# A change to a kernel

A Trainium2 kernel in raw Bass for eight cores. Each change is traced through the code before it is run; then its result is given, and at the end why.

## The inputs

From the reference program:

~~~python
kernel_name = 'mk_macaron_d2_jaxref_r4_1ac6cd'
~~~

The reference program's inputs, by name, type and shape, before any split over the cores:

~~~text
L0_attn_x: float32 [2, 2048, 256]
L0_attn_norm1_w: float32 [256]
L0_attn_norm2_w: float32 [256]
L0_attn_in_proj_w: float32 [1280, 256]
L0_attn_out_proj_w: float32 [256, 256]
L0_attn_fc_w: float32 [1024, 256]
L0_attn_proj_w: float32 [256, 1024]
L0_ffn_gamma: float32 [256]
L0_ffn_beta: float32 [256]
L0_ffn_w_q: float32 [2048, 256]
L0_ffn_keys: float32 [8, 64, 2, 128]
L0_ffn_key_in: float32 [4096, 256]
L0_ffn_key_out: float32 [4096, 256]
L1_attn_wq: float32 [16, 256, 16]
L1_attn_bq: float32 [16, 1, 16]
L1_attn_wk: float32 [16, 256, 16]
L1_attn_bk: float32 [16, 1, 16]
L1_attn_wv: float32 [16, 256, 16]
L1_attn_bv: float32 [16, 1, 16]
L1_attn_wo: float32 [256, 256]
L1_attn_bo: float32 [256]
L1_ffn_gate_W: float32 [256, 8]
L1_ffn_gate_b: float32 [8]
L1_ffn_expert_W: float32 [8, 256, 256]
L1_ffn_expert_b: float32 [8, 256]
~~~

## The kernel

This version passes the check below. Parts that the changes do not touch are left out, as marked.

~~~python
from contextlib import ExitStack
import numpy as np
import concourse.bass as bass
from concourse import mybir
F32 = mybir.dt.float32
F16 = mybir.dt.float16
BF16 = mybir.dt.bfloat16
U32 = mybir.dt.uint32
U16 = mybir.dt.uint16
ALU = mybir.AluOpType
ACT = mybir.ActivationFunctionType
AX_X = mybir.AxisListType.X
P = 128
D = 256
DH = D // P
LN_EPS = 1e-5
def wait_count(eng, sem, count):
    if count > 0:
        eng.wait_ge(sem, count)
# ... lines 20 to 38 left out
    def sem(self, name):
        self.sems.append(self.nc.alloc_semaphore(name=f"{self.name}_{name}"))
        return self.sems[-1]
# ... lines 42 to 53 left out
def row_statistics(c, st, NT, mean, rstd, var_eps=None, x=None, x_in=None):
# ... lines 55 to 84 left out
    def root(act):
        act.wait_ge(var_ready, 1)
        act.activation(w[0][:], w[1][:], ACT.Sqrt).then_inc(root_ready, 1)
# ... lines 88 to 97 left out
def peer_ffn(nc, name, x, st, ident, ident16, NALL, NT, w, yT_dram, keys_dram, x_in=None):
    gamma, beta, w_q, keysT, key_inT, key_out = w
    H, K, NK, KD = 8, 8, 64, 128
    NE = NK * NK
    NJ = NE // P
    JG = 4
# ... lines 104 to 107 left out
    NB = 4
    MQ = P // 2 // NB
    WS = 4096.0
    KS = 64.0
# ... lines 112 to 115 left out
    with Chip(nc, name) as c:
# ... lines 117 to 134 left out
        with Chip(nc, name + "a") as a:
# ... lines 136 to 155 left out
            w_in, gb_in = a.sem("w_in"), a.sem("gb_in")
# ... lines 157 to 176 left out
            def loads(sp):
# ... lines 178 to 180 left out
                sp.dma_start(wq[:], w_q.rearrange("(r k) d -> k r d", k=KD)).then_inc(w_in, 16)
                sp.dma_start(kT[:], keysT).then_inc(w_in, 16)
# ... lines 183 to 185 left out
            with nc.Block() as block:
# ... lines 187 to 274 left out
                def _(pe):
# ... lines 276 to 283 left out
                    def fold(n):
                        hd, half = n // 2, n % 2
                        if n == 0:
                            pe.wait_ge(w_in, 32)
# ... lines 288 to 307 left out
                def _(act):
# ... lines 309 to 324 left out
                    for n, pairs in enumerate(FOLDS):
                        pairs_of(act, FOLDS[n - 1] if n else 2, pairs, yT_pair)
                        act.wait_ge(folded, n + 1)
                        act.activation(wc[:, n // 2, (n % 2) * 512:(n % 2 + 1) * 512], psW[:, n % 2, :],
                                       ACT.Copy).then_inc(fold_copied, 1)
                    pairs_of(act, FOLDS[-1], PAIRS, yT_pair)
                    act.wait_ge(var_ready, 1)
                    act.activation(rt[:], rv[:], ACT.Sqrt).then_inc(root_ready, 1)
# ... lines 333 to 341 left out
        with Chip(nc, name + "b") as b:
# ... lines 343 to 387 left out
            consts = b.sem("consts")
# ... lines 389 to 403 left out
            def before(t, g, back):
                return divmod(NG * t + g - back, NG)
            with nc.Block() as block:
                @block.gpsimd
                def _(pool):
                    pool.iota(iota8[:], [[1, K], [0, 2 * HK]], base=0, channel_multiplier=0)
                    pool.iota(iota128[:], [[1, P]], base=0, channel_multiplier=0,
                              allow_small_or_imprecise_dtypes=True).then_inc(consts, 1)
                    def step(t, i, k=None):
                        for g in range(NG):
                            for i in splits(t, g):
                                pool.wait_ge(out_high, i + 1)
                                pool.tensor_tensor(piece_of(keyout, 1, i), G[:, i % RING, :], piece_of(keyout, 0, i),
                                                   ALU.subtract).then_inc(out_low, 1)
# ... lines 418 to 442 left out
                def _(pe):
                    PASSES = ((0, 0), (0, 1), (1, 0))
                    def experts(t, g, k, i):
# ... lines 446 to 450 left out
                        for j in range(JG):
                            for h in range(DH):
                                at = h * NE + (g * JG + j) * P
# ... lines 454 to 458 left out
                    def subtract(t, g):
# ... lines 460 to 529 left out
                def _(act):
                    def split_high(t, g):
                        for i in splits(t, g):
                            act.wait_ge(out_in[i % RING], 16 * (i // RING + 1))
                            act.activation(piece_of(keyout, 0, i), G[:, i % RING, :], ACT.Copy, scale=KS)
                            act.activation(G[:, i % RING, :], G[:, i % RING, :], ACT.Copy, scale=KS).then_inc(out_high, 1)
                    def high(t, g):
                        act.wait_ge(prod_ready, NG * t + g + 1)
                        wait_count(act, prod_used, NG * t + g - RING + 1)
                        act.activation(GP[:, g % RING, 0, :], bank(t, g), ACT.Copy).then_inc(high_ready, 1)
                    def low(t, g):
                        act.wait_ge(rest_ready, NG * t + g + 1)
                        act.activation(GP[:, g % RING, 1, :], bank(t, g), ACT.Copy).then_inc(parts_ready, 1)
                    def step(t, i, k=None):
                        k = t % 2 if k is None else k
                        u = t + LEAD
                        for g in range(NG):
# ... lines 547 to 568 left out
                            if g == 3 and has(t + 3):
# ... lines 570 to 572 left out
                                act.activation(turned[:, H:2 * H, :], topi[:, H:2 * H, :], ACT.Copy).then_inc(topf_ready, 1)
                            if g % 2 == 1 and has(t + 1):
# ... lines 575 to 579 left out
                                act.activation(dst, src, ACT.Copy, scale=PS / WS).then_inc(A_ready, 1)
                            if g == 6 and has(t + 3):
                                act.wait_ge(expo_ready, t + 4)
                                act.activation(ex[:], expo[:], ACT.Exp, scale=1 / KS).then_inc(ex_ready, 1)
                            if g in (4, 6) and has(u):
# ... lines 585 to 587 left out
                                act.activation(sim[:, half * 512:(half + 1) * 512], psS[:], ACT.Copy).then_inc(sim_copied, 1)
# ... lines 589 to 593 left out
                def _(dve):
# ... lines 595 to 602 left out
                    def factors(u, h, stage, k):
# ... lines 604 to 606 left out
                        def count(width):
# ... lines 608 to 623 left out
                    def picks(u, g):
# ... lines 625 to 640 left out
                        elif g == 3:
                            dve.drain()
                            dve.tensor_tensor(expo[:], best[:], best[:, 0:1, :].broadcast_to([P, K, H]),
                                              ALU.subtract).then_inc(expo_ready, 1)
# ... lines 645 to 716 left out
                    dve.wait_ge(consts, 1)
# ... lines 718 to 721 left out
def moe_ffn(nc, name, x, st, ident, NT, w, tokens=None, x_stored=None):
# ... lines 723 to 725 left out
    KS = 512.0
# ... lines 727 to 730 left out
    with Chip(nc, name) as c:
# ... lines 732 to 759 left out
        w_in, consts = c.sem("w_in"), c.sem("consts")
        y_ready, turned, turn_copied = c.sem("y_ready"), c.sem("turned"), c.sem("turn_copied")
        w_high, w_split, parts_ready = c.sem("w_high"), c.sem("w_split"), c.sem("parts_ready")
# ... lines 763 to 780 left out
        def loads(sp):
            sp.dma_start(gw[:], gate_w.rearrange("(h p) e -> p h e", p=P)).then_inc(w_in, 16)
            sp.dma_start(gb[:], gate_b.rearrange("(e a) -> e a", a=1)).then_inc(w_in, 16)
            sp.dma_start(eb[:], expert_b).then_inc(w_in, 16)
            for h in range(DH):
                sp.dma_start(ew[:, h, :].rearrange("p (e f) -> p e f", e=E),
                             expert_w.rearrange("e (h p) f -> h p e f", p=P)[h]).then_inc(w_in, 16)
        _, statistics, root = row_statistics(c, st, NT, mean, rstd)
        with nc.Block() as block:
            @block.gpsimd
            def _(pool):
                pool.iota(iota[:], [[1, E]], base=0, channel_multiplier=0).then_inc(consts, 1)
                def step(n, k):
                    for half in range(2 if has(n + 1) else 0):
                        pool.wait_ge(turn_copied, turns_before(n + 1) + half + 1)
                        tiles = slice(2 * half, 2 * half + 2)
                        pool.tensor_tensor(yTp[:, 1 - k, 1, tiles, :, :], yT[:, 1 - k, tiles, :, :],
                                           yTp[:, 1 - k, 0, tiles, :, :], ALU.subtract).then_inc(parts_ready, 1)
# ... lines 799 to 811 left out
            def _(pe):
# ... lines 813 to 827 left out
                def bias(n, half):
# ... lines 829 to 834 left out
                def logits(n, k):
                    if n == 0:
                        pe.wait_ge(w_in, 16 * (3 + DH))
# ... lines 838 to 879 left out
            def _(act):
# ... lines 881 to 892 left out
                def step(n, k):
# ... lines 894 to 896 left out
                    if n == -1:
                        act.wait_ge(w_in, 16 * (3 + DH))
                        for h in range(DH):
                            act.activation(ewp[:, 0, h, :], ew[:, h, :], ACT.Copy, scale=KS).then_inc(w_high, 1)
                    if has(n):
                        copy_comb(n)
                    if has(n + 1):
                        act.wait_ge(gate_done, n + 2)
                        wait_count(act, logits_done, n + 1)
                        act.activation(lgT[:], psL[0:E, :], ACT.Identity, bias=gb[:]).then_inc(gate_copied, 1)
# ... lines 907 to 910 left out
            def _(dve):
                statistics(dve)
                def normalise(n):
                    wait_count(dve, turned, turns_before(n - 1) + 2 if n > 0 else 0)
                    for a in range(GT):
                        t = GT * n + a
                        ins = dve.tensor_scalar(y[:, a, :], tile_of(x, t), mean[:, one(t)], rstd[:, one(t)],
                                                ALU.subtract, ALU.mult)
                    ins.then_inc(y_ready, 1)
# ... lines 920 to 978 left out
                dve.wait_ge(consts, 1)
                def step(n, k):
                    if n == -1:
                        normalise(0)
                        for h in range(DH):
                            dve.wait_ge(w_high, h + 1)
                            dve.scalar_tensor_tensor(out=ewp[:, 1, h, :], in0=ew[:, h, :], scalar=KS, in1=ewp[:, 0, h, :],
                                                     op0=ALU.mult, op1=ALU.subtract).then_inc(w_split, 1)
                        dve.tensor_scalar(eb[:], eb[:], KS, None, ALU.mult).then_inc(w_split, 1)
                    for u in range(DUOS):
# ... lines 989 to 994 left out
                        if u == 3 and has(n + 2):
                            normalise(n + 2)
# ... lines 997 to 1013 left out
def recurrent_block(nc, name, x, st, ident, NT, SEQ, w):
    norm1, norm2, in_projT, out_projT, fcT, projT = w
# ... lines 1016 to 1018 left out
    SEG = GT * P
    NS = NT // GT
    PARTS = 5
    F = fcT.shape[2]
    MF = F // P
    KS = 512.0
# ... lines 1025 to 1027 left out
    with Chip(nc, name) as c:
        mean, rstd, var_eps = c.sb("mean", [P, NT]), c.sb("rstd", [P, NT]), c.sb("var_eps", [P, NT])
        hid = c.sb("hid", [P, MF, SEG])
        odd = c.sb("odd", [P, PARTS * DH * SEG])
        assert MF * D == DH * F and 2 * DH * F <= MF * SEG and D <= SEG
        flat_hid = hid[:].rearrange("p m n -> p (m n)")
        wi = odd[:, 0:DH * PARTS * D].rearrange("p (h n) -> p h n", h=DH)
        wf = flat_hid[:, 0:DH * F].rearrange("p (h n) -> p h n", h=DH)
        wp = flat_hid[:, DH * F:2 * DH * F].rearrange("p (m n) -> p m n", m=MF)
        wo = c.sb("wo", [P, DH, D])
        wip = c.sb("wip", [P, 2, DH, PARTS * D], F16)
        wfp = c.sb("wfp", [P, 2, DH, F], F16)
        wpp = c.sb("wpp", [P, 2, MF, D], F16)
        n1, n2 = c.sb("n1", [P, DH]), c.sb("n2", [P, DH])
        scale1 = c.sb("scale1", [P, NT])
        t1, t2, t3 = c.sb("t1", [P, NT]), c.sb("t2", [P, NT]), c.sb("t3", [P, NT])
        heads = c.sb("heads", [P, P])
        goes_on = c.sb("goes_on", [P, NS])
        two_bias, q_eps, r_eps = c.sb("two_bias", [P, 1]), c.sb("q_eps", [P, 1]), c.sb("r_eps", [P, 1])
# ... lines 1047 to 1052 left out
        qq, rq = seg("qq"), seg("rq")
# ... lines 1054 to 1059 left out
        h2T = c.sb("h2T", [P, DH, SEG])
        h2p = c.sb("h2p", [P, 2, DH, SEG], F16)
        hidp = c.sb("hidp", [P, 2, MF, SEG], F16)
        PR = 3
        psR = c.ps("psR", [P, PR, 512])
        psT = c.ps("psT", [P, 512])
        psX = c.ps("psX", [P, 2, 512])
        psM = c.ps("psM", [P, 2, 512])
        w_in, wi_in, consts, sq1_ready, root1_ready, weights_ready = (
            c.sem(n) for n in ("w_in", "wi_in", "consts", "sq1_ready", "root1_ready", "weights_ready"))
        y_ready, turned, turn_copied, filled, emptied = (
            c.sem(n) for n in ("y_ready", "turned", "turn_copied", "filled", "emptied"))
        qq_ready, mixed_ready, attn_done, x1_ready, ms_ready, root2_ready, h2_ready = (
            c.sem(n) for n in ("qq_ready", "mixed_ready", "attn_done", "x1_ready", "ms_ready", "root2_ready", "h2_ready"))
        mlp_done, mlp_added = c.sem("mlp_done"), c.sem("mlp_added")
        w_scaled, w_high, hid_high, h1_parts, h2_parts, hid_parts = (
            c.sem(n) for n in ("w_scaled", "w_high", "hid_high", "h1_parts", "h2_parts", "hid_parts"))
        TILES_P = PARTS * DH
        def runs(n):
            return 0 <= n < NS
        def run(eng, step):
            for n in range(-2, NS + 2):
# ... lines 1082 to 1101 stand in the diff
            sp.dma_start(wp, projT).then_inc(w_in, 16)
        _, statistics, root = row_statistics(c, st, NT, mean, rstd, var_eps)
        with nc.Block() as block:
            @block.gpsimd
            def _(pool):
                pool.memset(heads[:], 1.0 / HD).then_inc(consts, 1)
                pool.memset(goes_on[:], 1.0).then_inc(consts, 1)
# ... lines 1109 to 1111 left out
                pool.memset(q_eps[:], QEPS)
                pool.memset(r_eps[:], 1e-6)
                pool.wait_ge(consts, 2)
                hv = heads[:].rearrange("p (h d) -> p h d", d=HD)
                pool.affine_select(out=hv, in_=hv, compare_op=ALU.is_ge, fill=0.0, base=0,
                                   pattern=[[-HD, P // HD], [0, HD]], channel_multiplier=1).then_inc(consts, 1)
                pool.memset(goes_on[:].rearrange("p (b s) -> p b s", s=SEQ // SEG)[:, :, 0:1], 0.0)
                pool.wait_ge(consts, 3)
                pool.affine_select(out=hv, in_=hv, compare_op=ALU.is_ge, fill=0.0, base=HD - 1,
                                   pattern=[[HD, P // HD], [0, HD]], channel_multiplier=-1).then_inc(consts, 1)
                def low_turned(src, parts, base, done):
                    for half in range(2):
                        cols = slice(2 * half * P, 2 * (half + 1) * P)
                        pool.wait_ge(turn_copied, base + half + 1)
                        pool.tensor_tensor(parts[:, 1, :, cols], src[:, :, cols], parts[:, 0, :, cols], ALU.subtract
                                           ).then_inc(done, 1)
                def step(n, k):
                    if runs(n + 2):
                        low_turned(h1T, h1p, turns_h1(n), h1_parts)
# ... lines 1131 to 1136 stand in the diff
                run(pool, step)
            @block.sync
            def _(sp):
                loads(sp)
            @block.tensor
            def _(pe):
                pe.wait_ge(consts, 4)
                def turn(src, base, half):
                    wait_count(pe, turn_copied, base + half)
                    for hh in range(DH):
                        for b in range(2):
                            mm = pe.transpose(psT[:, (2 * hh + b) * P:(2 * hh + b + 1) * P],
                                              src[:, 2 * half + b, hh * P:(hh + 1) * P], ident[:])
                    mm.then_inc(turned, 1)
                def mlp(n, tiles):
                    if not runs(n):
                        return
                    if 0 in tiles:
                        pe.wait_ge(hid_parts, MF * (n + 1))
                        wait_count(pe, mlp_added, n)
                    for t in tiles:
                        for m in range(MF):
                            for e, (hpart, wpart) in enumerate(PASSES):
                                mm = pe.matmul(psM[:, t // 2, (t % 2) * D:(t % 2 + 1) * D],
                                               hidp[:, hpart, m, t * P:(t + 1) * P], wpp[:, wpart, m, :],
# ... lines 1162 to 1168 stand in the diff
                        for t in range(GT):
                            for hh in range(DH):
                                mm = pe.matmul(psX[:, t // 2, (t % 2) * D:(t % 2 + 1) * D],
                                               mixed[:, hh, t * P:(t + 1) * P], wo[:, hh, :],
                                               start=(hh == 0), stop=(hh == DH - 1))
# ... lines 1174 to 1180 stand in the diff
                            wait_count(pe, emptied, at - PR + 1)
                            for hh in range(DH):
                                for e, (wpart, hpart) in enumerate(PASSES):
                                    mm = pe.matmul(psR[:, at % PR, :], wip[:, wpart, hh, m * P:(m + 1) * P],
                                                   h1p[:, hpart, hh, :], start=(hh == 0 and e == 0),
                                                   stop=(hh == DH - 1 and e == 2))
                            mm.then_inc(filled, 1)
# ... lines 1188 to 1200 stand in the diff
                    if runs(n - 1):
                        pe.wait_ge(h2_ready, n)
                        turn(h2, turns_h2(n), 0)
                    mlp(n - 2, (2,))
                    if runs(n - 1):
                        turn(h2, turns_h2(n), 1)
                    mlp(n - 2, (3,))
# ... lines 1208 to 1214 stand in the diff
                            for hh in range(DH):
                                for e, (wpart, hpart) in enumerate(PASSES):
                                    mm = pe.matmul(psR[:, at % PR, :], wfp[:, wpart, hh, m * P:(m + 1) * P],
                                                   h2p[:, hpart, hh, :], start=(hh == 0 and e == 0),
                                                   stop=(hh == DH - 1 and e == 2))
                            mm.then_inc(filled, 1)
                run(pe, step)
            @block.scalar
            def _(act):
                root(act)
                act.wait_ge(sq1_ready, 1)
                act.activation(t2[:], t1[:], ACT.Sqrt).then_inc(root1_ready, 1)
                act.wait_ge(consts, 4)
                def copy_turned(dst, parts, base, half):
# ... lines 1229 to 1231 left out
                    act.activation(dst[:, :, cols], src, ACT.Copy)
                    act.activation(parts[:, 0, :, cols], src, ACT.Copy).then_inc(turn_copied, 1)
                def mean_square(n):
                    act.wait_ge(x1_ready, n + 1)
                    for t in range(GT):
                        if t:
                            act.drain()
                        act.activation(sq[:], x1[:, t, :], ACT.Square, accum_out=ms[:, t:t + 1])
                    act.drain()
                    act.activation(root2[:], ms[:], ACT.Sqrt, bias=r_eps[:], scale=1.0 / D).then_inc(root2_ready, 1)
# ... lines 1242 to 1248 stand in the diff
                            act.wait_ge(filled, proj_base(n) + m + 1)
                            dst = FIVE[1 - k][:, m // DH, m % DH, :]
                            src = psR[:, (proj_base(n) + m) % PR, :]
                            part = "qkvag"[m // DH]
                            if part in "qv":
                                ins = act.activation(dst, src, ACT.Copy, scale=1 / KS)
                            elif part == "k":
                                ins = act.activation(dst, src, ACT.Tanh, scale=1 / KS)
                            elif part == "a":
                                ins = act.activation(dst, src, ACT.Sigmoid, bias=two_bias[:], scale=1 / KS)
                            else:
                                ins = act.activation(dst, src, ACT.Sigmoid, scale=1 / KS)
                            ins.then_inc(emptied, 1)
# ... lines 1262 to 1274 stand in the diff
                        wait_count(act, h2_parts, 2 * (n - 1))
                        for half in range(2):
                            copy_turned(h2T, h2p, turns_h2(n), half)
                        wait_count(act, hid_parts, MF * (n - 1))
                        wait_count(act, mlp_done, n - 1)
                        for m in range(MF):
                            act.wait_ge(filled, fc_base(n) + m + 1)
                            act.activation(hid[:, m, :], psR[:, (fc_base(n) + m) % PR, :], ACT.Silu, scale=1 / KS).then_inc(emptied, 1)
# ... lines 1283 to 1293 stand in the diff
                statistics(dve)
                dve.tensor_scalar(t1[:], var_eps[:], -LN_EPS, None, ALU.add)
                dve.tensor_tensor(t2[:], rstd[:], rstd[:], ALU.mult)
                dve.drain()
                dve.tensor_tensor(t3[:], t1[:], t2[:], ALU.mult)
                dve.drain()
                dve.tensor_scalar(t1[:], t3[:], 1e-6, None, ALU.add).then_inc(sq1_ready, 1)
                dve.wait_ge(root1_ready, 1)
                dve.reciprocal(scale1[:], t2[:])
                dve.drain()
# ... lines 1304 to 1311 stand in the diff
                    dve.memset(t3[:, 0:1], 0.0).then_inc(w_scaled, 1)
                dve.wait_ge(consts, 4)
                starts = lambda ap: ap.rearrange("p h (n c) -> p h n c", c=CH)[:, :, :, 0]
                def normalise(n):
                    wait_count(dve, turned, turns_h1(n - 3) + 2 if n > 0 else 0)
                    for b in range(GT):
                        t = GT * n + b
                        ins = dve.tensor_scalar(y[:, b, :], tile_of(x, t), mean[:, one(t)], scale1[:, one(t)],
                                                ALU.subtract, ALU.mult)
                    ins.then_inc(y_ready, 1)
# ... lines 1322 to 1334 left out
                    if runs(n - 1):
                        second_norm(n - 1)
                def recurrence(n, parity):
                    five_of = FIVE[parity]
# ... lines 1339 to 1344 stand in the diff
                    dve.tensor_tensor(k, k, v, ALU.mult)
                    dve.tensor_scalar(a, a, 0.6, 0.9995, ALU.max, ALU.min)
                    dve.drain()
                    dve.tensor_copy(starts(first[:]), starts(a))
                    dve.drain()
                    for hh in range(DH):
                        dve.tensor_tensor_scan(prefix[:, hh, :], a[:, hh, :], first[:, hh, :], 0.0, ALU.mult, ALU.max)
                    dve.drain()
                    dve.tensor_scalar(ratio[:], prefix[:], 1e6, 1.0, ALU.mult, ALU.min)
                    (late_part if n == NS - 1 else middle_part)(n)
# ... lines 1355 to 1357 left out
                    for hh in range(DH):
                        dve.tensor_tensor_scan(acc[:, hh, :], a[:, hh, :], ratio[:, hh, :], state[:, hh:hh + 1],
                                               ALU.mult, ALU.add)
                    dve.drain()
                    if n < NS - 1:
# ... lines 1363 to 1365 left out
                    if n < NS - 1:
                        late_part(n)
                    dve.wait_ge(emptied, rms_base(n) + 2)
                    dve.reciprocal(rq[:], rq[:])
                    dve.drain()
                    dve.tensor_tensor(acc[:], acc[:], rq[:], ALU.mult)
                    dve.drain()
                    dve.tensor_tensor(acc[:], acc[:], v, ALU.subtract)
# ... lines 1374 to 1377 left out
                    dve.tensor_tensor(mixed[:], acc[:], v, ALU.add).then_inc(mixed_ready, 1)
                def finish(n):
# ... lines 1380 to 1382 left out
                    dve.scalar_tensor_tensor(out=xs, in0=psM[:].rearrange("p a n -> p (a n)"), scalar=RES / KS, in1=xs,
                                             op0=ALU.mult, op1=ALU.add).then_inc(mlp_added, 1)
                def first_residual(n):
                    for b in range(GT):
                        t = GT * n + b
                        dve.tensor_scalar(x1[:, b, :], tile_of(x, t), mean[:, one(t)], rstd[:, one(t)],
                                          ALU.subtract, ALU.mult)
# ... lines 1390 to 1392 left out
                    dve.scalar_tensor_tensor(out=x1f, in0=psX[:].rearrange("p a n -> p (a n)"), scalar=RES, in1=x1f,
                                             op0=ALU.mult, op1=ALU.add).then_inc(x1_ready, 1)
                    dve.drain()
                    t = GT * n
# ... lines 1397 to 1422 stand in the diff
                        finish(n - 2)
                def row_stats(n):
                    if runs(n):
                        for t in range(GT * n, GT * (n + 1)):
                            dve.bn_stats(st[:, t, :], x[:, t, :])
                run(dve, step)
                dve.drain()
                row_stats(NS - 1)
def attention(nc, name, x, st, ident, identb, NB, NOWN, w, q_dram, k_dram, max_dram):
    wqk, bqk, wv, bv, woT, bo = w
    NH, HD = 16, 16
    NT = NB + NOWN
# ... lines 1435 to 1442 left out
    SCALE = float(1.0 / np.sqrt(HD))
    KB = 4
# ... lines 1445 to 1448 left out
    NGK = NB // GT
    HEADS_M = P // HD
    assert NB == KB * ST and SQ == 512 and GT * P == 512
    with Chip(nc, name) as c:
        vaug = c.sb("vaug", [P, NH, NB, HD + 1])
        att = c.sb("att", [P, NH, ST, HD])
        with Chip(nc, name + "a") as a:
# ... lines 1456 to 1464 left out
            parts = a.sb("parts", [P, 2, DH, 3, 512], BF16)
            psT, psR, psV = a.ps("psT", [P, 2, 512]), a.ps("psR", [P, 2, DH, 512]), a.ps("psV", [P, 2, 512])
            w_in, y_ready, turned, turn_copied, qk_done, qk_copied, split_ready, v_done, v_copied = (
                a.sem(n) for n in ("w_in", "y_ready", "turned", "turn_copied", "qk_done", "qk_copied",
                                   "split_ready", "v_done", "v_copied"))
            stored = [a.sem(f"stored{k}") for k in range(2)]
            def loads(sp):
                sp.dma_start(wqk_sb[:], wqk).then_inc(w_in, 16)
                sp.dma_start(bqk_sb[:], bqk).then_inc(w_in, 16)
                sp.dma_start(wv_sb[:], wv).then_inc(w_in, 16)
                sp.dma_start(bv_sb[:], bv).then_inc(w_in, 16)
# ... lines 1476 to 1478 left out
            with nc.Block() as block:
# ... lines 1480 to 1483 left out
                def _(sp):
                    loads(sp)
                    for g in range(NG):
                        sp.wait_ge(split_ready, g + 1)
                        dst, at = (k_dram, g * 512) if g < NGK else (q_dram, 0)
                        for m in range(DH):
                            heads = slice(m * HEADS_M, (m + 1) * HEADS_M)
                            for part in range(3):
                                sp.dma_start(dst[heads, part, :, at:at + 512], parts[:, g % 2, m, part, :]
# ... lines 1493 to 1496 left out
                def _(dve):
                    statistics(dve)
                    def normalise(g):
                        wait_count(dve, turned, 2 * (g - 1))
                        for q in range(GT):
                            t = g * GT + q
                            ins = dve.tensor_scalar(y[:, g % 2, q, :], x[:, t, :], mean[:, one(t)], rstd[:, one(t)],
                                                    ALU.subtract, ALU.mult)
                        ins.then_inc(y_ready, 1)
# ... lines 1506 to 1528 left out
                def _(pe):
# ... lines 1530 to 1539 left out
                    for g in range(NG):
                        if g == 0:
                            pe.wait_ge(w_in, 64)
# ... lines 1543 to 1561 left out
                def _(act):
# ... lines 1563 to 1572 left out
                    for g in range(NG):
                        if g == 0:
                            act.wait_ge(w_in, 64)
# ... lines 1576 to 1587 left out
        with Chip(nc, name + "b") as u_:
# ... lines 1589 to 1605 left out
            (consts, zeroed, ones_there, scores_done, slot_read, m_ready, m_turned, m_stored, m_in, keys_done, exp_ready, pv_done,
             vh_ready, o_copied, o_turned) = (
                u_.sem(n) for n in ("consts", "zeroed", "ones_there", "scores_done", "slot_read", "m_ready", "m_turned", "m_stored",
# ... lines 1609 to 1613 left out
            def runs(n):
                return 0 <= n < NH
# ... lines 1616 to 1622 left out
            with nc.Block() as block:
                @block.gpsimd
                def _(pool):
                    pool.memset(mcat[:], 0.0).then_inc(consts, 1)
                    pool.wait_ge(consts, 1)
# ... lines 1628 to 1655 left out
                def _(pe):
# ... lines 1657 to 1666 left out
                    def by_key(n, t, kb):
                        at = NB * n + KB * t + kb
                        if t == 0 and kb == 0:
                            pe.wait_ge(m_in, 16 * (n + 1))
                        wait_count(pe, exp_ready, at - 2)
# ... lines 1672 to 1712 left out
                def _(act):
                    for n in steps:
                        for t in range(ST):
                            if runs(n):
                                wait_count(act, pv_done, ST * n + t - RP + 1)
                                for kb in range(KB):
                                    at = NB * n + KB * t + kb
                                    act.wait_ge(keys_done, at + 1)
                                    act.activation(pt[:, (ST * n + t) % RP, kb, :], psE[:, at % 3, :], ACT.Exp,
                                                   scale=SCALE).then_inc(exp_ready, 1)
                            if t == 1 and runs(n - 1):
                                act.wait_ge(pv_done, ST * n)
                                wait_count(act, o_turned, n - 1)
                                act.activation(oS[:], psO[:], ACT.Copy).then_inc(o_copied, 1)
                @block.vector
                def _(dve):
                    dve.wait_ge(consts, 1)
                    part_of = lambda j: mcat[:, j * ST:(j + 1) * ST]
                    def maxima(v):
# ... lines 1732 to 1742 left out
                        dve.tensor_tensor(part_of(2), mr[:], part_of(1), ALU.subtract).then_inc(m_ready, 1)
# ... lines 1744 to 1769 left out
        with Chip(nc, name + "c") as o:
# ... lines 1771 to 1775 left out
            w_in, gathered, turned, turn_copied, projected, added = (
                o.sem(n) for n in ("w_in", "gathered", "turned", "turn_copied", "projected", "added"))
            with nc.Block() as block:
                @block.sync
                def _(sp):
                    sp.dma_start(wo_sb[:], woT).then_inc(w_in, 16)
                    sp.dma_start(bo_sb[:], bo).then_inc(w_in, 16)
                @block.vector
                def _(dve):
# ... lines 1785 to 1787 left out
                    dve.wait_ge(w_in, 32)
# ... lines 1789 to 1798 left out
                def _(pe):
# ... lines 1800 to 1805 left out
                    def project(t):
                        if t == 0:
                            pe.wait_ge(w_in, 32)
# ... lines 1809 to 1863 left out
def build(nc, a, out, q_dram, k_dram, max_dram, yT_dram, keys_dram):
    tokens = out.rearrange("(t p) d -> p t d", p=P)
    x_in = a["x"].rearrange("(t p) d -> p t d", p=P)
    NALL, NB, NOWN = x_in.shape[1], SEQ // P, tokens.shape[1]
# ... lines 1868 to 1884 left out
def kernel(L0_attn_x, L0_attn_norm1_w, L0_attn_norm2_w, L0_attn_in_proj_w, L0_attn_out_proj_w, L0_attn_fc_w,
# ... lines 1886 to 1917 left out
    q_dram = nc.dram_tensor("q_scratch", (16, 3, D // 16, own), BF16, kind="Internal").ap()
    k_dram = nc.dram_tensor("k_scratch", (16, 3, D // 16, S), BF16, kind="Internal").ap()
# ... lines 1920 to 1925 left out
~~~

## The check

Each version is built for the chip and then run in the instruction-level simulator with its race detector on. The run must end, and the outputs must be finite and agree with the reference within bounds. A version can fail by a data race, a semaphore race, a deadlock, NaN or inf, wrong values, a read of memory that it has not written, or a refusal by the build. The simulator fills memory that was never written with NaN and refuses most reads of bytes that still belong to an earlier tile.

## Change 1, to the kernel above

~~~diff
--- before.py
+++ after.py
@@ -1082,20 +1082,25 @@
                 step(n, n % 2)
         def before(n, uses):
             return sum(uses(e) for e in range(-2, n))
+        def step_base(n):
+            return before(n, lambda e: TILES_P * runs(e + 1) + MF * runs(e - 1) + DH * runs(e))
+        def heads_first(n):
+            return n == 0
         def proj_base(n):
-            return before(n, lambda e: TILES_P * runs(e + 1) + MF * runs(e - 1) + DH * runs(e))
+            return step_base(n) + (DH * runs(n) if heads_first(n) else 0)
         def rms_base(n):
-            return proj_base(n) + TILES_P * runs(n + 1)
+            return step_base(n) + (0 if heads_first(n) else TILES_P * runs(n + 1))
         def fc_base(n):
-            return rms_base(n) + DH * runs(n)
+            return step_base(n) + TILES_P * runs(n + 1) + DH * runs(n)
         def turns_h1(n):
             return before(n, lambda e: 2 * runs(e - 1) + 2 * runs(e + 2))
         def turns_h2(n):
             return turns_h1(n) + 2 * runs(n + 2)
-        SPLIT = ((wi, wip), (wf, wfp), (wp, wpp))
+        REST = ((wf, wfp), (wp, wpp))
         def loads(sp):
             sp.dma_start(n1[:], norm1).then_inc(wi_in, 16)
-            sp.dma_start(wi, in_projT).then_inc(wi_in, 16)
+            for hh in range(DH):
+                sp.dma_start(wi[:, hh, :], in_projT[:, hh, :]).then_inc(wi_in, 16)
             sp.dma_start(n2[:], norm2).then_inc(w_in, 16)
             sp.dma_start(wf, fcT).then_inc(w_in, 16)
             sp.dma_start(wo[:], out_projT).then_inc(w_in, 16)
@@ -1131,6 +1136,8 @@
                     if runs(n - 1):
                         low_turned(h2T, h2p, turns_h2(n), h2_parts)
                         for m in range(MF):
+                            if n == NS and m % 2:
+                                continue
                             pool.wait_ge(hid_high, MF * (n - 1) + m + 1)
                             pool.tensor_tensor(hidp[:, 1, m, :], hid[:, m, :], hidp[:, 0, m, :], ALU.subtract
                                                ).then_inc(hid_parts, 1)
@@ -1162,7 +1169,16 @@
                                                start=(m == 0 and e == 0), stop=(m == MF - 1 and e == 2))
                     if GT - 1 in tiles:
                         mm.then_inc(mlp_done, 1)
+                def head_sums(n):
+                    pe.wait_ge(qq_ready, n + 1)
+                    for hh in range(DH):
+                        at = rms_base(n) + hh
+                        wait_count(pe, emptied, at - PR + 1)
+                        pe.matmul(psR[:, at % PR, :], heads[:], qq[:, hh, :], start=True, stop=True
+                                  ).then_inc(filled, 1)
                 def step(n, k):
+                    if heads_first(n):
+                        head_sums(n)
                     if runs(n - 1):
                         pe.wait_ge(mixed_ready, n)
                         wait_count(pe, x1_ready, n - 1)
@@ -1174,7 +1190,7 @@
                         mm.then_inc(attn_done, 1)
                     if runs(n + 1):
                         if n == -1:
-                            pe.wait_ge(weights_ready, 1)
+                            pe.wait_ge(weights_ready, DH)
                         pe.wait_ge(h1_parts, 2 * (n + 2))
                         for m in range(TILES_P):
                             at = proj_base(n) + m
@@ -1188,13 +1204,8 @@
                     if runs(n + 2):
                         pe.wait_ge(y_ready, n + 3)
                         turn(y, turns_h1(n), 0)
-                    if runs(n):
-                        pe.wait_ge(qq_ready, n + 1)
-                        for hh in range(DH):
-                            at = rms_base(n) + hh
-                            wait_count(pe, emptied, at - PR + 1)
-                            pe.matmul(psR[:, at % PR, :], heads[:], qq[:, hh, :], start=True, stop=True
-                                      ).then_inc(filled, 1)
+                    if runs(n) and not heads_first(n):
+                        head_sums(n)
                     if runs(n + 2):
                         turn(y, turns_h1(n), 1)
                     mlp(n - 2, (0, 1))
@@ -1208,7 +1219,7 @@
                     if runs(n - 1):
                         pe.wait_ge(h2_parts, 2 * n)
                         if n == 1:
-                            pe.wait_ge(weights_ready, 3)
+                            pe.wait_ge(weights_ready, DH + 2)
                         for m in range(MF):
                             at = fc_base(n) + m
                             wait_count(pe, emptied, at - PR + 1)
@@ -1242,7 +1253,19 @@
                 def hid_parts_high(n, m):
                     act.wait_ge(emptied, fc_base(n) + m + 1)
                     act.activation(hidp[:, 0, m, :], hid[:, m, :], ACT.Copy).then_inc(hid_high, 1)
+                def roots(n):
+                    wait_count(act, mixed_ready, n)
+                    for hh in range(DH):
+                        act.wait_ge(filled, rms_base(n) + hh + 1)
+                        act.activation(rq[:, hh, :], psR[:, (rms_base(n) + hh) % PR, :], ACT.Sqrt, bias=q_eps[:]).then_inc(emptied, 1)
+                def in_weights_high(hh):
+                    act.wait_ge(w_scaled, hh + 1)
+                    act.activation(wip[:, 0, hh, :], wi[:, hh, :], ACT.Copy, scale=KS).then_inc(w_high, 1)
                 def step(n, k):
+                    if heads_first(n):
+                        roots(n)
+                    if n == -2:
+                        in_weights_high(0)
                     if runs(n + 1):
                         wait_count(act, mixed_ready, n)
                         for m in range(TILES_P):
@@ -1262,13 +1285,12 @@
                     if runs(n + 2):
                         wait_count(act, h1_parts, 2 * (n + 2))
                         copy_turned(h1T, h1p, turns_h1(n), 0)
+                    if n == -2:
+                        in_weights_high(1)
                     if runs(n - 1):
                         mean_square(n - 1)
-                    if runs(n):
-                        wait_count(act, mixed_ready, n)
-                        for hh in range(DH):
-                            act.wait_ge(filled, rms_base(n) + hh + 1)
-                            act.activation(rq[:, hh, :], psR[:, (rms_base(n) + hh) % PR, :], ACT.Sqrt, bias=q_eps[:]).then_inc(emptied, 1)
+                    if runs(n) and not heads_first(n):
+                        roots(n)
                     if runs(n + 2):
                         copy_turned(h1T, h1p, turns_h1(n), 1)
                     if runs(n - 1):
@@ -1283,11 +1305,10 @@
                             if m > 0:
                                 hid_parts_high(n, m - 1)
                         hid_parts_high(n, MF - 1)
-                    if n in (-2, -1):
-                        for e, (w, parts) in enumerate(SPLIT):
-                            if (e == 0) == (n == -2):
-                                act.wait_ge(w_scaled, min(e + 1, 2))
-                                act.activation(parts[:, 0, :, :], w, ACT.Copy, scale=KS).then_inc(w_high, 1)
+                    if n == -1:
+                        act.wait_ge(w_scaled, DH + 1)
+                        for w, parts in REST:
+                            act.activation(parts[:, 0, :, :], w, ACT.Copy, scale=KS).then_inc(w_high, 1)
                 run(act, step)
             @block.vector
             def _(dve):
@@ -1304,8 +1325,15 @@
                 newton(dve, scale1[:], t1[:], t3[:])
                 dve.tensor_tensor(scale1[:], scale1[:], rstd[:], ALU.mult)
                 dve.drain()
-                def scale_weights(w, n, arrived, count):
-                    dve.wait_ge(arrived, count)
+                def scale_in_weights(hh):
+                    dve.wait_ge(wi_in, 32 + 16 * hh)
+                    dve.tensor_scalar(wi[:, hh, :], wi[:, hh, :], n1[:, hh:hh + 1], None, ALU.mult).then_inc(w_scaled, 1)
+                def in_weights_low(hh):
+                    dve.wait_ge(w_high, hh + 1)
+                    dve.scalar_tensor_tensor(out=wip[:, 1, hh, :], in0=wi[:, hh, :], scalar=KS, in1=wip[:, 0, hh, :],
+                                             op0=ALU.mult, op1=ALU.subtract).then_inc(weights_ready, 1)
+                def scale_rest(w, n):
+                    dve.wait_ge(w_in, 64)
                     for hh in range(DH):
                         dve.tensor_scalar(w[:, hh, :], w[:, hh, :], n[:, hh:hh + 1], None, ALU.mult)
                     dve.drain()
@@ -1339,6 +1367,8 @@
                     q, k, v, a, g = (five_of[:, part] for part in range(PARTS))
                     dve.wait_ge(emptied, proj_base(n - 1) + 2)
                     dve.tensor_tensor(qq[:], q, q, ALU.mult).then_inc(qq_ready, 1)
+                    if heads_first(n):
+                        normalise(n + 2)
                     if n == NS - 1:
                         middle_part(n)
                     dve.wait_ge(emptied, proj_base(n - 1) + 8)
@@ -1397,26 +1427,34 @@
                     xs = x[:, t:t + GT, :].rearrange("p a n -> p (a n)")
                     dve.tensor_tensor(xs, xs, x1f, ALU.add)
                 def split_rest(e):
-                    w, parts = SPLIT[e]
-                    dve.wait_ge(w_high, e + 1)
+                    w, parts = REST[e]
+                    dve.wait_ge(w_high, DH + e + 1)
                     dve.scalar_tensor_tensor(out=parts[:, 1, :, :], in0=w, scalar=KS, in1=parts[:, 0, :, :],
                                              op0=ALU.mult, op1=ALU.subtract).then_inc(weights_ready, 1)
                 def step(n, k):
-                    if runs(n + 2):
+                    if n == -2:
+                        scale_in_weights(0)
+                    if runs(n + 2) and not heads_first(n):
                         normalise(n + 2)
                     if n == -2:
-                        scale_weights(wi, n1, wi_in, 32)
-                        split_rest(0)
+                        scale_in_weights(1)
+                        in_weights_low(0)
+                        in_weights_low(1)
                     if n == -1:
-                        scale_weights(wf, n2, w_in, 64)
+                        scale_rest(wf, n2)
                     if runs(n):
                         recurrence(n, k)
                         if n == 0:
+                            split_rest(0)
                             split_rest(1)
-                            split_rest(2)
                     else:
                         middle_part(n)
                         late_part(n)
+                    if n == NS:
+                        for m in range(1, MF, 2):
+                            dve.wait_ge(hid_high, MF * (n - 1) + m + 1)
+                            dve.tensor_tensor(hidp[:, 1, m, :], hid[:, m, :], hidp[:, 0, m, :], ALU.subtract
+                                              ).then_inc(hid_parts, 1)
                     dve.drain()
                     row_stats(n - 3)
                     if runs(n - 2):
~~~

### Trace

1. Hunks in order.
- Bases: `step_base` is new, and `proj_base`, `rms_base`, `fc_base` are rebuilt on it, with `heads_first(n)` true only at n = 0. This moves psR slots and `filled`/`emptied` counts.
- `SPLIT` becomes `REST` (wf, wp). The `wi` load becomes DH = 2 DMAs, both on `wi_in`.
- Pool: at n == NS, odd m of the `hidp` low part is skipped.
- PE: `head_sums` is factored out and runs first at n = 0. The `weights_ready` waits are DH and DH + 2.
- ACT: `roots` is moved likewise, and `in_weights_high(0/1)` is new. The rest waits `w_scaled` DH + 1.
- DVE: `scale_in_weights`, `in_weights_low` and `scale_rest` are new. `normalise(n + 2)` moves inside `recurrence` at n = 0. `split_rest` is renumbered. DVE writes odd m of `hidp` at n == NS.

2. psR numbering. TILES_P = 10, DH = 2, PR = 3.
- step_base(-2) and step_base(-1) are 0, because `runs(-1)` is false for e = -2.
- step_base(0) = 10 (e = -1 contributes TILES_P·runs(0)). So rms_base(0) = 10, proj_base(0) = 12, fc_base(0) = 22.
- PE at step 0 issues `head_sums` at 10 and 11, then projections at 12 to 21. ACT at step 0 runs `roots` on 10 and 11, then projections from `filled` 13. Both queues use the same order.
- step_base(1) = 10 + 10 + 0 + 2 = 22, so rms_base(1) = 32 and proj_base(1) = 22, in the old order with `not heads_first(n)`. fc_base(1) = 22 + 10 + 2 = 34 when `runs(2)` holds.
- At the end, n = NS gives step_base = rms_base = fc_base, with no projection or heads. The count closes.

3. Can step 0 deadlock? PE `head_sums(0)` waits `qq_ready` 1. DVE gives it after `dve.wait_ge(emptied, proj_base(n - 1) + 2)` = 2, which ACT provides in step -1.
- ACT `roots(0)` waits `filled` 11 and 12, from PE. `wait_count(act, mixed_ready, 0)` is empty.
- PE then waits `h1_parts` 4, which comes from step -2 and -1 turns, and later `y_ready` 3 from `normalise(2)`. DVE reaches that right after the qq multiply. `normalise(2)` waits `turned` turns_h1(-1) + 2 = 4, given by PE in step -1.
- DVE's next waits are `emptied` 8 (step -1) and `emptied` rms_base(0) + 2 = 12, from `roots`. No cycle appears.

4. Do the removed heads waits travel along? `qq_ready`, `emptied`, `filled` and `mixed_ready` all reappear in `head_sums` and `roots`. At n = 0 the value at = 10 waits `emptied` 8, and slot 10 % 3 = 1 was last used by tile 7, which `emptied` 8 covers.

5. Projection 1 at step 0 writes `FIVE[1 - k]` with k = 0, while `recurrence(0, 0)` reads `FIVE[0]`. If `FIVE[1]` is the `odd` buffer that holds `wi`, its readers have finished: PE passed `weights_ready` DH before any `filled`. The definition of FIVE is left out, but this order holds for either layout.

6. Scaling chain at step -2. DVE: scale 0 (`w_scaled` 1), `normalise(0)`, scale 1 (`w_scaled` 2), low 0 waits `w_high` 1, low 1 waits `w_high` 2.
- ACT: high 0 waits `w_scaled` 1; `copy_turned` needs the PE turn, which needs `normalise(0)`; high 1 waits `w_scaled` 2. This is acyclic.
- DVE reads its own scaled `wi[:, hh, :]` only after `w_high` hh + 1, which follows `w_scaled` hh + 1. Same-engine read-after-write is therefore ordered through ACT.
- `in_weights_low` is fp32 and fp16 input with fp16 output, all in SBUF from partition 0, the same form as `split_rest`.

7. What supplies `wi_in`? The loads are
`sp.dma_start(n1[:], norm1).then_inc(wi_in, 16)` and, for hh = 0, 1, `sp.dma_start(wi[:, hh, :], in_projT[:, hh, :]).then_inc(wi_in, 16)`.
SP issues all three with no wait between them, for a total of 48. The consumer is `dve.wait_ge(wi_in, 32 + 16 * hh)`.
- For hh = 1 the wait is 48, the full total, which is sound.
- For hh = 0 the wait is 32 while three DMAs may be in flight.

8. Does 32 mean that n1 and half 0 have landed? The Trainium skill's "DMA: Bandwidth & Descriptors" states that completion is not FIFO per issuing engine. It adds that with DMAs in flight on one semaphore, early engine completions of a later DMA can fill the count of an earlier one. Here n1 16 plus half 0 at 10 plus half 1 at 6 gives 32, with part of half 0 missing. Half 1 at 16 plus n1 at 16 also gives 32. So different sets of increments can meet this wait.

9. Is there a line that orders them anyway? Before the change, the wait was `scale_weights(wi, n1, wi_in, 32)` with exactly two DMAs, the full total. The other printed wait on DMAs in this block, `w_in` 64 for n2, wf, wo and wp, also takes the whole total. `loads(sp)` is straight issue, and DVE has no other wait on half 0: `statistics(dve)` and `root1_ready` concern x. Nothing closes it. The tensor_scalar at hh = 0 then reads and writes `wi[:, 0, :]` while its DMA may still be writing, so a data race on the bytes goes with it. The wait itself is the ambiguous point.

10. Remaining places. The rest weights: `w_scaled` reaches 3 with the memset after a drain, and ACT waits DH + 1 = 3. `w_high` 3 and 4 match `DH + e + 1`. `weights_ready` reaches 4, and PE waits 4 at n = 1, after DVE's step 0. These agree.

11. Split of `hidp` at n == NS. Pool and DVE both increment `hid_parts`. Of its printed waits, ACT's MF·(NS - 1) passes before any step-NS `hid_high`, hence before either engine's new increments. PE's MF·NS in `mlp(NS - 1)` needs all of them. Neither is ambiguous. The overwrite of `hidp` is guarded by ACT's `mlp_done` NS - 1, passed before `hid_high`.
- DVE waiting there blocks `finish(NS - 2)`, but PE's `mlp(NS - 2)` needs only `mlp_added` NS - 2, from step NS - 1. No hang follows.

12. Weighing. The base arithmetic, the moved heads and the last-step split close. The one fault is the partial wait of 32 on `wi_in`, shared by three unordered DMAs, reached in DVE's setup before any block output. A race detector that checks which increments can satisfy a wait should report it at that wait, ahead of any value error. The forecast is a semaphore race, with a data race on `wi[:, 0, :]` as the alternative report.

Verdict before the run: it fails with a semaphore race (chance of passing: 5 in 100).

### Result

The version failed with a semaphore race.

~~~text
SemaphoreRace: DVE (I-30266) waits for semaphore $102 mix_wi_in >= 32, which can be met by SP (I-27432) (incremented it to 16), SP (I-27433) (incremented it to 32) and also by SP (I-27433) (incremented it to 32), SP (I-27434) (incremented it to 48): on hardware the wait may pass after either.
~~~

## Trying a fix

Steps 7 to 9 found this. SP (I-27432), (I-27433) and (I-27434) are the DMAs of n1, half 0 and half 1; DVE (I-30266) is the hh = 0 wait for 32 of 48 on mix_wi_in. Half 1 needs a semaphore of its own.

~~~diff
--- before.py
+++ after.py
@@ -1073,4 +1073,5 @@
             c.sem(n) for n in ("qq_ready", "mixed_ready", "attn_done", "x1_ready", "ms_ready", "root2_ready", "h2_ready"))
         mlp_done, mlp_added = c.sem("mlp_done"), c.sem("mlp_added")
+        wi_late = c.sem("wi_late")
         w_scaled, w_high, hid_high, h1_parts, h2_parts, hid_parts = (
             c.sem(n) for n in ("w_scaled", "w_high", "hid_high", "h1_parts", "h2_parts", "hid_parts"))
@@ -1101,5 +1102,5 @@
             sp.dma_start(n1[:], norm1).then_inc(wi_in, 16)
             for hh in range(DH):
-                sp.dma_start(wi[:, hh, :], in_projT[:, hh, :]).then_inc(wi_in, 16)
+                sp.dma_start(wi[:, hh, :], in_projT[:, hh, :]).then_inc((wi_in, wi_late)[hh], 16)
             sp.dma_start(n2[:], norm2).then_inc(w_in, 16)
             sp.dma_start(wf, fcT).then_inc(w_in, 16)
@@ -1327,5 +1328,5 @@
                 dve.drain()
                 def scale_in_weights(hh):
-                    dve.wait_ge(wi_in, 32 + 16 * hh)
+                    dve.wait_ge((wi_in, wi_late)[hh], (32, 16)[hh])
                     dve.tensor_scalar(wi[:, hh, :], wi[:, hh, :], n1[:, hh:hh + 1], None, ALU.mult).then_inc(w_scaled, 1)
                 def in_weights_low(hh):
~~~

The wait for 32 on wi_in now takes its whole total, n1 and half 0, and the wait for 16 on wi_late takes all of half 1. n1 is covered for both halves by the earlier wait. One more semaphore is allocated. The remaining risk is a fault behind this one, in the moved head sums or the shared hid_parts; recounting them shows none, though some lines are left out. Chance of passing: 88 in 100.

The patched version passed the check.

The run confirms that full-total waits, 32 on `wi_in` and 16 on `wi_late`, satisfy the check; the patched version was not run on a chip. The patch cures the fault. It keeps the split load and the early scaling of half 0, and adds no order beyond what the scaling needs. The forecast's recount of the head sums and `hid_parts` agrees with the pass, though it left open lines that are not printed.

## Why change 1 failed

With the split load three unordered DMAs feed `wi_in`, 48 in all, and the hh = 0 wait takes 32. The message gives the sets n1 with half 0 and half 0 with half 1, so n1 itself may be missing. A wait on a semaphore shared by unordered DMAs in flight identifies them only when it takes their whole total. The Trainium skill's "DMA: Bandwidth & Descriptors" gives the rule: completion is not FIFO per issuing engine. Before the change only two DMAs fed `wi_in`, so 32 was the total. By that page a chip could be harmed too: DVE may scale stale bytes or scale by a stale n1, or late DMA bytes may replace scaled ones. No chip run shows it.

The trace in hindsight. The forecast was right, and steps 7 to 9 decided it. The recount of the rest agrees with the pass of the patched version: bases 10, 12 and 22 at n = 0, and 22, 32 and 34 at n = 1; slot 1 for entry 10, behind `emptied` 8; `weights_ready` 4. Step 5 touches the left-out definition of FIVE but argues an order that holds for either layout. The split of `hidp` from step 11 stayed as it was and passed. The data race on `wi[:, 0, :]`, named as a companion, was not reported; the patched version removes it with the same waits.

To carry over. When one load is split into several DMAs on a shared semaphore so that a consumer can start early, check that each wait takes the total of everything issued on that semaphore that may have landed by then. An increment left out of the count is safe only when it is ordered after the wait or after the increments that the wait counts. Pieces that are in flight together and waited for one by one need a semaphore each; otherwise the consumer waits for their whole total first, or a later piece's issue is ordered after the wait for the earlier one or after its increment.
